# A change to a kernel

A Trainium2 kernel in raw Bass. Each change is traced through the code before it is run; then its result is given, and at the end why.

## The inputs

From the reference program:

~~~python
kernel_name = 'mk_xattn_ffn_d4_seqx_r8_913e8e'
~~~

The reference program's inputs, by name, type and shape:

~~~text
x: float32 [8, 256, 128]
ctx_1024: float32 [8, 64, 128]
L0_xattn_Wq: float32 [128, 128]
L0_xattn_Wkv: float32 [128, 16]
L0_xattn_Wo: float32 [128, 128]
L0_ffn_norm_g: float32 [128]
L0_ffn_norm_b: float32 [128]
L0_ffn_slot_g: float32 [128]
L0_ffn_slot_b: float32 [128]
L0_ffn_scale: float32 [1]
L0_ffn_slot_embeds: float32 [16, 64, 128]
L0_ffn_Wg: float32 [16, 128, 256]
L0_ffn_bg: float32 [16, 256]
L0_ffn_Wu: float32 [16, 128, 256]
L0_ffn_bu: float32 [16, 256]
L0_ffn_Wd: float32 [16, 256, 128]
L0_ffn_bd: float32 [16, 128]
L1_xattn_w_sim: float32 [384]
L1_xattn_b_sim: float32 [1]
L1_xattn_W_qv: float32 [512, 128]
L1_xattn_b_qv: float32 [128]
L1_ffn_gate_w: float32 [64, 128]
L1_ffn_gate_bias: float32 [64]
L1_ffn_Wg: float32 [64, 88, 128]
L1_ffn_Wu: float32 [64, 88, 128]
L1_ffn_Wd: float32 [64, 128, 88]
L1_ffn_Sg: float32 [176, 128]
L1_ffn_Su: float32 [176, 128]
L1_ffn_Sd: float32 [128, 176]
L2_xattn_Wq_w: float32 [128, 128]
L2_xattn_Wq_b: float32 [128]
L2_xattn_Wk_w: float32 [128, 128]
L2_xattn_Wk_b: float32 [128]
L2_xattn_Wv_w: float32 [128, 128]
L2_xattn_Wv_b: float32 [128]
L2_ffn_router_w: float32 [8, 128]
L2_ffn_w1: float32 [128, 1536]
L2_ffn_w2: float32 [1536, 128]
L3_xattn_Wk: float32 [128, 128]
L3_xattn_Wv: float32 [128, 128]
L3_xattn_bv: float32 [128]
L3_xattn_Wq: float32 [128, 128]
L3_xattn_bq: float32 [128]
L3_xattn_Wo: float32 [128, 128]
L3_xattn_bo: float32 [128]
L3_ffn_w1: float32 [512, 128]
L3_ffn_conv_w: float32 [512, 1, 3]
L3_ffn_conv_b: float32 [512]
L3_ffn_w2: float32 [128, 512]
~~~

## The kernel

This version passes the check below. Parts that the changes do not touch are left out, as marked.

~~~python
from contextlib import ExitStack
import concourse.bass as bass
from concourse import mybir
ALU = mybir.AluOpType
ACT = mybir.ActivationFunctionType
AX = mybir.AxisListType
F32 = mybir.dt.float32
BF16 = mybir.dt.bfloat16
F32R = mybir.dt.float32r
P = 128
B, N, D = 8, 256, 128
C = 64
T = B * N
# ... lines 14 to 40 left out
def build_program(nc, A, out):
    with ExitStack() as ctx:
# ... lines 43 to 92 left out
        xall = xw[:, 0:2 * T].rearrange("p (h t) -> p h t", h=2)
# ... lines 94 to 148 left out
        slotsT = carve(E0, B, S0)
# ... lines 150 to 276 left out
        xh_hi = sem("xh_hi")
        xh_lo = sem("xh_lo")
# ... lines 279 to 322 left out
        slots_sb = sem("slots_sb")
        eg_ready = sem("eg_ready")
        eu_ready = sem("eu_ready")
# ... lines 326 to 408 left out
        def later(step, k):
            return not isinstance(step, int) or step >= k
# ... lines 411 to 418 left out
        def norm_half(q, half):
            return xall[:, half, 512 * q:512 * q + 512]
# ... lines 421 to 424 left out
        def logit_part(b, c0, n):
            return PT[:, c0:c0 + n, bass.ds(b * N, N)]
        def shift_row(b):
            return xn[:, bass.ds(b * TB, TB), :].rearrange("p a n -> p (a n)")
# ... lines 429 to 459 left out
        def _(sp):
# ... lines 461 to 482 left out
            def load_egu(e, k, free):
                sp.wait_ge(wgu_lo, free)
                sp.dma_start(egu[:, k, :], A["egu"][bass.ds(e, 1), :, :].rearrange("a p n -> (a p) n")).then_inc(egu_in[k], 16)
            def load_edn(e, k, free):
                sp.wait_ge(ed_ready, free)
                sp.dma_start(edn[:, k, :], A["edn"][bass.ds(e, 1), :, :].rearrange("a p n -> (a p) n")).then_inc(edn_in[k], 16)
# ... lines 489 to 502 left out
            def load_gu(c, k, free):
                sp.wait_ge(wgu_lo, free + STEPS0)
                sp.dma_start(w1gu(k), A["w1"][bass.ds(c, 1), :, 0:2 * P].rearrange("a p n -> (a p) n")).then_inc(egu_in[k], 16)
            def load_dn(c, k, free):
                sp.wait_ge(wdn_lo, free)
                sp.dma_start(w1dn(k), A["w1"][bass.ds(c, 1), :, 2 * P:3 * P].rearrange("a p n -> (a p) n")).then_inc(edn_in[k], 16)
# ... lines 509 to 531 left out
        def _(pool):
# ... lines 533 to 560 left out
            def ln_power(L, g):
                s = slice(4 * g, 4 * g + 4)
                pool.wait_ge(ln_var, NG * L + g + 1)
                if applied_by_act(L, g):
                    pool.tensor_tensor(stats[:, s, 0], wide(zero[:, :], 4), mv[:, s, 0], ALU.subtract)
# ... lines 566 to 572 left out
                if applied_behind(L, g):
# ... lines 574 to 578 left out
                    then(pool.tensor_tensor(xn[:, s, :], X[:, s, :], wide(mv[:, s, 0:1], 4, D), ALU.subtract))
                    pool.tensor_tensor(xn[:, s, :], xn[:, s, :], wide(rstd[:, s].unsqueeze(2), 4, D), ALU.mult).then_inc(ln_xn, 1)
            def gate_up0_low(n, k, f):
                pool.wait_ge(wgu_hi, n + 1)
                pool.tensor_tensor(wgu_pair(f, 1), egu_part(k, f), wgu_pair(f, 0).bitcast(F32), ALU.subtract).then_inc(wgu_lo, 1)
            def experts0_low():
                gate_up0_low(0, 0, 0)
                def shifted(b, j):
# ... lines 587 to 589 left out
                    pool.tensor_tensor(part, part, wide(shift_row(b).unsqueeze(1), 2, N), ALU.subtract).then_inc(pt_shifted, 1)
                def expert_pair(i, last=False):
                    for k in range(2):
                        for f in range(2):
# ... lines 594 to 596 left out
                            if later(i, 1):
# ... lines 598 to 605 left out
            def gate_up1_low(c, slot):
                pool.wait_ge(wgu_hi, c + 1 + STEPS0)
                pool.tensor_tensor(wgu[:, slot, 1, :], w1gu(slot), wgu[:, slot, 0, :].bitcast(F32), ALU.subtract).then_inc(wgu_lo, 1)
            def down1_low(c, slot):
                pool.wait_ge(wdn_hi, c + 1)
                pool.tensor_tensor(wdn[:, slot, 1, :], w1dn(slot), wdn[:, slot, 0, :].bitcast(F32), ALU.subtract).then_inc(wdn_lo, 1)
            def hidden1_low(n, s):
                pool.wait_ge(hh_hi, n + 1)
                pool.tensor_tensor(hh[:, s % 4, 1, :], h1[:, s % 2, :], hh[:, s % 4, 0, :].bitcast(F32), ALU.subtract).then_inc(hh_lo, 1)
            def experts1_low():
# ... lines 616 to 620 left out
                for q in range(NG):
                    r = slice(4 * q, 4 * q + 4)
                    pool.wait_ge(rw_done, q + 1)
                    pool.tensor_copy(rw[:, r, 1, :], rw[:, r, 0, :]).then_inc(rw_twice, 1)
                for g in range(NG):
                    pool.wait_ge(sd_sb, g + 1)
                    r = slice(4 * g, 4 * g + 4)
                    pool.tensor_tensor(X[:, r, :], X[:, r, :], oT[:, 512 * g:512 * g + 512].rearrange("p (t d) -> p t d", t=4), ALU.add)
                def chunk_group(j, last=False):
                    for s in range(4 * RG):
# ... lines 631 to 634 left out
                        if later(j, 1) or s:
# ... lines 636 to 643 left out
            def hidden2_low(n):
                pool.wait_ge(hh_hi, DONE1 + n + 1)
                pool.tensor_tensor(hh[:, n % 4, 1, :], h2[:, n % 2, :], hh[:, n % 4, 0, :].bitcast(F32), ALU.subtract).then_inc(hh_lo, 1)
            def w2_low(part):
                c = slice(NC2 // 2 * part, NC2 // 2 * (part + 1))
                pool.wait_ge(wgu_hi, STEPS0 + NC1 + 1 + part)
                pool.tensor_tensor(w2r[:, 1, c], w2all[:, c], w2r[:, 0, c].bitcast(F32), ALU.subtract).then_inc(wgu_lo, 1)
# ... lines 651 to 653 left out
            def quantised_norm():
                def scaled(g):
                    s = slice(4 * g, 4 * g + 4)
                    pool.wait_ge(qi_done, 2 * g + 1)
                    pool.tensor_tensor(qa[:, s, :], xn[:, s, :], wide(qs3[:, s].unsqueeze(2), 4, D), ALU.mult).then_inc(ln_rstd, 1)
                for g in range(NG):
                    s = slice(4 * g, 4 * g + 4)
# ... lines 661 to 663 left out
                    then(pool.tensor_tensor(xn[:, s, :], X[:, s, :], wide(mv[:, s, 0:1], 4, D), ALU.subtract))
                    pool.tensor_tensor(xn[:, s, :], xn[:, s, :], wide(rstd[:, s].unsqueeze(2), 4, D), ALU.mult).then_inc(ln_xn, 1)
                    scaled(g)
            for L in range(LAYERS):
# ... lines 668 to 675 left out
                if L == 0:
# ... lines 677 to 698 left out
                    then(pool.tensor_tensor(slot_n, slot_raw, wide(srstd[:, 2, :].unsqueeze(2), ES // P, D), ALU.subtract))
# ... lines 700 to 708 left out
                if L == 1:
# ... lines 710 to 716 left out
                    pool.wait_ge(xh_lo, E0)
# ... lines 718 to 741 left out
                if L == 5:
                    pool.wait_ge(ln_xn, NG * 5 + NG)
                    for g in range(NG):
                        r = slice(512 * g, 512 * g + 512)
                        pool.wait_ge(xh_hi, E0 + NG + g + 1)
                        pool.tensor_tensor(norm_half(g, 1), xnT[:, r], norm_half(g, 0).bitcast(F32), ALU.subtract).then_inc(xh_lo, 1)
                    pool.wait_ge(rw_done, NG + 1)
                    w2_low(1)
                    experts2_low()
                if L == 6:
                    for k in range(3):
                        pool.wait_ge(w3_hi, k + 1)
                        pool.tensor_tensor(hh[:, k, 1, :], w3f[:, k, :], hh[:, k, 0, :].bitcast(F32), ALU.subtract).then_inc(w3_lo, 1)
        @block.scalar
        def _(act):
            def copy(dst, src):
                return act.activation(dst, src, ACT.Copy)
            def load_table(func):
                act.activation(unused[:, :], epst[:, 0:1], func)
            def ln_evac_group(L, g):
                act.wait_ge(ln_tp, NG * L + g + 1)
                dst = xnT[:, 512 * g:512 * g + 512]
                if L == 1:
                    ins = act.activation(dst, bank(LN_BANKS[1][g]), ACT.Identity, scale=cols[:, COL["norm_g"]:COL["norm_g"] + 1],
                                         bias=cols[:, COL["norm_b"]:COL["norm_b"] + 1])
                else:
                    ins = copy(dst, bank(ln_bank(L, g)))
                ins.then_inc(ln_xnT, 1)
            def ln_evac(L):
                for g in range(NG):
                    ln_evac_group(L, g)
            act.wait_ge(kv_mm, 1)
            copy(krep, bank(5)).then_inc(krep_done, 1)
            def token_rows(g):
                act.wait_ge(ln_tp, g + 1)
                copy(xnT[:, 512 * g:512 * g + 512], bank(4)).then_inc(ln_xnT, 1)
            def queries(g):
                act.wait_ge(q_mm, g + 1)
                act.activation(qT[:, 512 * g:512 * g + 512], bank(4), ACT.Copy, scale=float(HD) ** -0.5).then_inc(q_sb, 1)
            def weight_rows(u):
                act.wait_ge(et_ready, u + 1)
                if u >= 2:
                    act.wait_ge(av_ready, u - 1)
                copy(simET[:, u % 2, :], psum[:, 4:6, :].rearrange("p a n -> p (a n)")).then_inc(et_sb, 1)
            token_rows(0)
            queries(0)
            for t in range(NT + 3):
                g = (t + 2) // 4
                if t == 1:
                    act.wait_ge(kv_mm, 2)
                    act.wait_ge(consts, 2)
                    vps = psum[:, 6, 256:256 + B * HD].rearrange("p (b d) -> p b d", b=B)
                    for par in range(2):
                        for r in range(2):
                            at = 16 * par + HD * r
                            last = copy(vstrip[C * r:C * r + C, :, par, at:at + HD], vps[C * r:C * r + C])
                    last.then_inc(vstrip_done, 1)
                if t % 4 == 2 and t < NT - 2:
                    token_rows(g)
                    queries(g)
                if 1 <= t <= NT:
                    weight_rows(t - 1)
                if t < NT:
                    act.wait_ge(sim_used, t + 1)
                    if t >= 2:
                        act.wait_ge(et_ready, t - 1)
                    act.activation(simE[:, t % 2, :], simS[:, t % 2].rearrange("p h k -> p (h k)"), ACT.Exp).then_inc(exp_done, 1)
                if t == NT:
                    act.wait_ge(se_n, 2)
                    for g in range(2):
                        act.wait_ge(se_tp, g + 1)
                        act.activation(seT[:, 512 * g:512 * g + 512], bank(g), ACT.Identity, scale=slot_gs[:, 0:1], bias=slot_gs[:, 1:2])\
                            .then_inc(se_T, 1)
                    for g in range(2):
                        ln_evac_group(1, g)
            def bexp(k):
                act.wait_ge(bmax_done, k + 1)
                if k >= 4:
                    act.wait_ge(bT_ready, k - 3)
                for c in range(2):
                    last = act.activation(qb[:, k % 4, c, :], logit_part(k // 4, 2 * (k % 4) + c, 1).rearrange("p a n -> p (a n)"), ACT.Exp, scale=-1.0,
                                          bias=nmB[:, k % 4, c:c + 1], accum_out=sumB[:, k % 4, c:c + 1])
                last.then_inc(bexp_done, 1)
            def gate_up0_high(n, i, k, f):
                act.wait_ge(egu_in[k], i * 16 + 16)
                if later(n, 2):
                    act.wait_ge(eu_ready, n - 1)
                copy(wgu_pair(f, 0), egu_part(k, f)).then_inc(wgu_hi, 1)
            def slots_evac(b, hf):
                act.wait_ge(slots_mm, 2 * b + hf + 1)
                act.activation(slotsT[:, 8 * hf:8 * hf + 8, b, :], bank(6 + hf).rearrange("p (e s) -> p e s", s=S0), ACT.Identity,
                               scale=cols[:, COL["norm_g"]:COL["norm_g"] + 1], bias=cols[:, COL["norm_b"]:COL["norm_b"] + 1])\
                    .then_inc(slots_sb, 1)
            bexp(0)
            bexp(1)
            bexp(2)
            for q in range(4 * B + 2):
                if q + 3 < 4 * B:
                    bexp(q + 3)
                if q in (4, 14):
                    ln_evac_group(1, 2 if q == 4 else NG - 1)
                if q == 4 * B - 4:
                    gate_up0_high(0, 0, 0, 0)
                if q == 4 * B - 2:
                    load_table(ACT.Gelu)
                if q >= 4 and q % 4 == 1:
                    slots_evac(q // 4 - 1, 1)
                if q % 4 == 3 and q < 4 * B:
                    slots_evac(q // 4, 0)
            def gelu(n, e, f):
                act.wait_ge(eg_ready, n + 1)
                if later(n, 2):
# ... lines 854 to 859 stand in the diff
                    act.wait_ge(eoT_tp[1], pairs_out)
                act.activation(eoT[:, :, k, :], bank(4 + k).rearrange("p (b s) -> p b s", s=S0), ACT.Identity,
                               bias=ebias[:, bass.ds(e, 1), 4:5].rearrange("p a b -> p (a b)")).then_inc(eo_sb, 1)
            def row_evac(b):
                act.wait_ge(least_mm, b * 2 + 2)
                copy(shift_row(b), psum[:, 7, N:2 * N]).then_inc(row_sb, 1)
            def combine_exp(t):
                act.wait_ge(pt_shifted, 4 * (t // TB) + 4)
                part = PT[:, :, P * t:P * t + P]
                act.activation(part, part, ACT.Exp, scale=-1.0).then_inc(pt_sb, 1)
            def eo_low(c):
                act.wait_ge(eoT_tp[0], c + 1)
                copy(eo[:, bass.ds(c, 1), 0:4, 0:D].rearrange("p a b o -> p (a b) o"), bank(6).rearrange("p (b o) -> p b o", o=D)).then_inc(eo_tok[0], 1)
            def expert_pair(i, last=False):
                for k in range(2):
                    for f in range(2):
                        n = i * 4 + (2 * k + f)
                        if f == 0:
                            gate_up0_high(n + 1, i, k, 1)
                        elif k == 0:
                            gate_up0_high(n + 1, i, 1, 0)
# ... lines 881 to 886 stand in the diff
                            eo_low(i - 2)
                row_evac(i)
            expert_pair(0)
            expert_pair(1)
            with act.Fori(2, E0 // 2 - 1) as i:
                expert_pair(i)
            expert_pair(E0 // 2 - 1, True)
            load_table(ACT.Exp)
            eo_evac(E0 - 2, 0, E0 // 2 - 1)
            eo_evac(E0 - 1, 1)
            combine_exp(0)
            eo_low(E0 // 2 - 2)
            eo_low(E0 // 2 - 1)
            for t in range(1, NT):
                combine_exp(t)
            def sim_rows(q):
                act.wait_ge(simT_mm, q + 2)
                act.activation(simT[:, q, :], psum[:, q % 2, 0:N], ACT.Identity, bias=dw2T[:, q:q + 1]).then_inc(simT_sb, 1)
            ln_evac_group(2, 0)
            act.wait_ge(simT_mm, 1)
            act.activation(dw2T, psum[:, 0, 0:B // 2], ACT.Identity, bias=scal[:, 1:2]).then_inc(simT_sb, 1)
            act.wait_ge(simT_sb, 1)
            sim_rows(0)
            ln_evac_group(2, 1)
            sim_rows(1)
            ln_evac_group(2, 2)
            sim_rows(2)
            ln_evac_group(2, 3)
            sim_rows(3)
            for hf in range(2):
                act.wait_ge(sim_sub, hf + 1)
                act.activation(e1[:, 8 * hf:8 * hf + 8, :], s1[:, 8 * hf:8 * hf + 8, :], ACT.Exp).then_inc(sim_exp, 1)
            act.wait_ge(bt_max, 1)
            act.activation(bt[0:B, :], psum[0:B, 7, 0:N], ACT.Exp, bias=bsm[0:B, 0:1], accum_out=bsm[0:B, 1:2]).then_inc(bt_exp, 1)
            for hf in range(2):
                act.wait_ge(aT_tp, hf + 1)
                copy(aT[:, 2 * hf:2 * hf + 2, :], bank(4 + hf).rearrange("p (q n) -> p q n", q=2)).then_inc(aT_sb, 1)
            act.wait_ge(bt_tp, 2)
            copy(btT, psum[:, 7, 256:256 + TB * B]).then_inc(btT_sb, 1)
            for g in range(NG):
                act.wait_ge(hq_mm, g + 1)
                copy(hq_part(hqT, g), bank(HQ_BANKS[g]).rearrange("p (q n) -> p q n", q=2)).then_inc(hq_sb, 1)
            act.wait_ge(hc_mm, 1)
            copy(hcT, psum[:, 7, 288:288 + B]).then_inc(hc_sb, 1)
            for g in range(NG):
                r = slice(512 * g, 512 * g + 512)
                act.wait_ge(ln_tp, NG * 3 + g + 1)
                copy(xnT[:, r], bank(LN_BANKS[3][g])).then_inc(ln_xnT, 1)
                copy(norm_half(g, 0), bank(LN_BANKS[3][g])).then_inc(xh_hi, 1)
            act.wait_ge(x_done, 3 * NT)
            for hf in range(2):
                act.wait_ge(rl_mm, hf + 1)
                act.activation(sc1[:, 8 * hf:8 * hf + 8, :], bank(hf).rearrange("p (t e) -> p t e", e=E1), ACT.Sigmoid).then_inc(rl_sig, 1)
            def gate_up1_high(c, slot, loaded):
                act.wait_ge(egu_in[slot], loaded)
                if later(c, 2):
                    act.wait_ge(up_ready, c * NG - NG)
                copy(wgu[:, slot, 0, :], w1gu(slot)).then_inc(wgu_hi, 1)
            def down1_high(c, slot, loaded):
                act.wait_ge(edn_in[slot], loaded)
                if later(c, 2):
                    act.wait_ge(down_done, c * NG - NG)
                copy(wdn[:, slot, 0, :], w1dn(slot)).then_inc(wdn_hi, 1)
            def silu1(n, k):
                act.wait_ge(gate_ready, n + 1)
                if later(n, 2):
                    act.wait_ge(prod_done, n - 1)
                act.activation(sil[:, k, :], bank(k), ACT.Silu).then_inc(nl_done, 1)
            def hidden1_high(n, s):
                act.wait_ge(hid_done, n + 1)
                if later(n, 4):
                    act.wait_ge(down_done, n - 3)
                copy(hh[:, s % 4, 0, :], h1[:, s % 2, :]).then_inc(hh_hi, 1)
            gate_up1_high(0, 0, 8 * E0 + 16)
            down1_high(0, 0, 8 * E0 + 16)
            act.wait_ge(pool_made, 2)
            copy(selr[:, :, :], sel1)
            for m in range(2 * NG):
                act.wait_ge(sg_ready, m + 1)
                act.activation(silS[0:I1, m, :], psum[0:I1, 3 + m % 2, :], ACT.Silu)
                copy(uS[0:I1, m, :], psum[0:I1, 5 + m % 2, :]).then_inc(sil_s, 1)
            for g in range(NG):
                act.wait_ge(sd_ready, g + 1)
                copy(oT[:, 512 * g:512 * g + 512], bank(SD_BANKS[g])).then_inc(sd_sb, 1)
            silu1(0, 0)
            silu1(1, 1)
            for q in range(NG):
                act.wait_ge(rw_tp, q + 1)
                copy(rwr[:, 512 * q:512 * q + 512], bank(4 + q)).then_inc(rwr_hi, 1)
            for k in range(2 * RG):
                act.wait_ge(rb_mm, 2 * k + 1)
                copy(rwb[:, k // 2, 1024 * (k % 2):1024 * (k % 2) + 512], bank(4 + 2 * (k % 2))).then_inc(rb_sb[0], 1)
            def chunk_group1(j, last=False):
                for s in range(4 * RG):
                    if later(j, 1) or s >= 2:
# ... lines 982 to 984 left out
                    if later(j, 1) or s:
# ... lines 986 to 994 left out
            for q in range(NG):
# ... lines 996 to 998 left out
                copy(oT[:, 512 * q:512 * q + 512], bank(4 + q)).then_inc(o1_done, 1)
# ... lines 1000 to 1009 left out
            def pairs_evac(n, hf):
                act.wait_ge(e2_tp, 2 * n + hf + 1)
                copy(e2T[:, 512 * hf:512 * hf + 512], bank(PAIRS_T[n] + hf)).then_inc(e2_sb, 1)
            def values_evac(to, hf, count, k):
                act.wait_ge(v2_mm, count)
                copy(to[:, B // 2 * hf:B // 2 * (hf + 1), :].rearrange("p b d -> p (b d)"), bank(k)).then_inc(v2_sb, 1)
            def w2_high(part):
                c = slice(NC2 // 4 * part, NC2 // 4 * (part + 1))
                return copy(w2r[:, 0, c], w2all[:, c])
# ... lines 1019 to 1025 left out
            copy(kq2, bank(6)).then_inc(qk2_sb, 1)
# ... lines 1027 to 1045 left out
            copy(k3T, bank(6)).then_inc(qk2_sb, 1)
# ... lines 1047 to 1050 left out
            copy(kq3, bank(4)).then_inc(qk2_sb, 1)
            def tokens5(g):
                r = slice(512 * g, 512 * g + 512)
                act.wait_ge(ln_tp, NG * 5 + g + 1)
                copy(xnT[:, r], bank(LN_BANKS[5][g])).then_inc(ln_xnT, 1)
            def tokens5_high(g):
                copy(norm_half(g, 0), bank(LN_BANKS[5][g])).then_inc(xh_hi, 1)
# ... lines 1058 to 1073 left out
            def hidden2_high(n):
# ... lines 1075 to 1077 left out
                copy(hh[:, n % 4, 0, :], h2[:, n % 2, :]).then_inc(hh_hi, 1)
            def row2(k):
                act.wait_ge(rb_mm, NG * RG + k + 1)
                copy(cB[:, k // NG, 512 * (k % NG):512 * (k % NG) + 512], bank(4 + k % NG)).then_inc(rb_sb[0], 1)
            act.wait_ge(rw_tp, NG + 2)
            copy(cT[0:3 * E2, 1024:2048], bank(7).bitcast(BF16)[0:3 * E2, :]).then_inc(rw_sb[1], 1)
# ... lines 1084 to 1090 left out
            for q in range(NG):
# ... lines 1092 to 1094 left out
                copy(o2T[:, 512 * q:512 * q + 512], bank(4 + q)).then_inc(o2_sb, 1)
            def weights3_high(k):
                copy(hh[:, k, 0, :], w3f[:, k, :]).then_inc(w3_hi, 1)
# ... lines 1098 to 1111 left out
            copy(cbias, conv_bias).then_inc(w3_hi, 1)
# ... lines 1113 to 1120 left out
            def token_high(g):
                act.wait_ge(xq_tp, g + 1)
                copy(padded(0, g), bank(2 + g % 2).rearrange("p (b n) -> p b n", b=2)).then_inc(xq_hi, 1)
# ... lines 1124 to 1137 left out
            def integers_in(u):
                q, ks = STEPS3[u]
                c = slice(NC3 * ks[0], NC3 * (ks[-1] + 1))
# ... lines 1141 to 1143 left out
                copy(giT[:, q % 2, c].rearrange("p c n -> p (c n)"), step_bank(u).bitcast(BF16)[:, P * c.start:P * c.stop]).then_inc(gi_sb, 1)
# ... lines 1145 to 1184 left out
        def _(dve):
# ... lines 1186 to 1190 left out
            def ln_stats(L, g):
# ... lines 1192 to 1205 left out
                s = slice(4 * g, 4 * g + 4)
# ... lines 1207 to 1210 left out
            def ln_apply(L, g):
# ... lines 1212 to 1214 left out
                for t in range(4 * g, 4 * g + 4):
                    last = dve.tensor_scalar(xn[:, t, :], X[:, t, :], mv[:, t, 0:1], rstd[:, t:t + 1], ALU.subtract, ALU.mult)
# ... lines 1217 to 1227 left out
            def norm_low(L, g):
                dve.wait_ge(xh_hi, E0 + NG * (L // 2 - 1) + g + 1)
                dve.tensor_tensor(norm_half(g, 1), bank(LN_BANKS[L][g]), norm_half(g, 0).bitcast(F32), ALU.subtract).then_inc(xh_lo, 1)
            def output_groups(L, base):
                for g in range(NG):
                    r = slice(4 * g, 4 * g + 4)
# ... lines 1234 to 1236 left out
                    if g >= 1 and not applied_behind(L, g - 1) and not applied_by_act(L, g - 1):
                        ln_apply(L, g - 1)
            def token_scales(g):
                r = slice(4 * g, 4 * g + 4)
                dve.wait_ge(ln_xn, NG * 7 + g + 1)
                then(dve.tensor_reduce(am3[:, r], xn[:, r, :], AX.X, ALU.max, apply_absolute_value=True))
                then(dve.tensor_scalar(rs3[:, r], am3[:, r], 1.0 / 127.0, 1e-5 / 127.0, ALU.mult, ALU.max))
                dve.reciprocal(qs3[:, r], rs3[:, r]).then_inc(qi_done, 1)
            def token_integers(g):
                r = slice(4 * g, 4 * g + 4)
                dve.wait_ge(ln_rstd, NG * 7 + g + 1)
                then(dve.tensor_scalar(qa[:, r, :], qa[:, r, :], MAGIC, MAGIC + 127.0, ALU.add, ALU.min))
                dve.tensor_scalar(qa[:, r, :], qa[:, r, :], MAGIC - 128.0, MAGIC, ALU.max, ALU.subtract).then_inc(qi_done, 1)
            def token_low(g):
                dve.wait_ge(xq_hi, g + 1)
                dve.tensor_tensor(padded(1, g), bank(2 + g % 2).rearrange("p (b n) -> p b n", b=2), padded(0, g).bitcast(F32), ALU.subtract)\
                    .then_inc(xq_lo, 1)
            ln_stats(0, 0)
            ln_apply(0, 0)
            dve.wait_ge(krep_done, 1)
            dve.wait_ge(consts, 2)
            dve.tensor_tensor(kbd[:, 0], wide(krep[:, 0:C].unsqueeze(1), H0 // 2, C),
                              wide(rowmask[:, :].unsqueeze(2), H0 // 2, C), ALU.mult).then_inc(kbd_done[0], 1)
            ln_stats(0, 1)
            def bmax(k):
                dve.wait_ge(bl_ready, k + 1)
                if k >= 4:
                    dve.wait_ge(bexp_done, k - 3)
                for c in range(2):
                    last = dve.tensor_tensor_reduce(
                        out=logit_part(k // 4, 2 * (k % 4) + c, 1).rearrange("p a n -> p (a n)"), in0=psum[:, k % 3, N * c:N * c + N],
                        in1=wide(zero[:, :], N), scale=-1.0, scalar=3.0e38, op0=ALU.add, op1=ALU.min,
                        accum_out=nmB[:, k % 4, c:c + 1])
                last.then_inc(bmax_done, 1)
            for t in range(NT + 3):
                if t < NT:
                    dve.wait_ge(sim_ready, t + 1)
                    sim = psum[:, 2 * (t % 2):2 * (t % 2) + 2, :].rearrange("p a (h k) -> p (a h) k", k=C)
                    then(dve.tensor_reduce(mx0[:, t % 2, :], sim, AX.X, ALU.max))
                    if t >= 2:
                        dve.wait_ge(exp_done, t - 1)
                    dve.tensor_tensor(simS[:, t % 2], sim, wide(mx0[:, t % 2, :].unsqueeze(2), H0, C), ALU.subtract).then_inc(sim_used, 1)
                if t in (0, 2):
                    ln_stats(0, 2 + t // 2)
                if t == 5:
                    dve.wait_ge(w_slots, 16 * N_SLOTS)
                    dve.tensor_scalar(slot_gs[:, :], cols[:, COL["slot_g"]:COL["slot_g"] + 2], scal[:, 0:1], None, ALU.mult).then_inc(se_n, 1)
                if 2 <= t <= NT + 1:
                    u = t - 2
                    dve.wait_ge(av_ready, u + 1)
                    then(dve.reciprocal(rden0, psum[:, 6, P:2 * P]))
                    dve.tensor_tensor(y0T[:, u % 2, :], psum[:, 6, 0:P], rden0, ALU.mult).then_inc(y_ready, 1)
                if t >= 3:
                    u = t - 3
                    dve.wait_ge(out_ready, u + 1)
                    dve.tensor_tensor(X[:, u, :], X[:, u, :], psum[:, 7, 0:D], ALU.add).then_inc(x_done, 1)
                    norm_behind(1, u)
                if t == NT + 1:
                    bmax(0)
            def brec(k):
                dve.wait_ge(bexp_done, k + 1)
                if k >= 4:
                    dve.wait_ge(bnorm_done, k - 3)
                dve.reciprocal(recB[:, k % 4, :], sumB[:, k % 4, :]).then_inc(brec_done, 1)
            def qt_evac(b, j):
                k = 4 * b + j
                dve.wait_ge(bT_ready, k + 1)
                if b >= 1:
                    dve.wait_ge(slots_mm, 2 * b - 1 + j // 2)
                dve.tensor_copy(qt[:, :, N * j:N * j + N], bank(4 + j % 2).rearrange("p (a n) -> p a n", a=TB)).then_inc(qt_sb, 1)
            bmax(1)
            brec(0)
            bmax(2)
            for q in range(4 * B):
                if q + 1 < 4 * B:
                    brec(q + 1)
                qt_evac(q // 4, q % 4)
                if q + 3 < 4 * B:
                    bmax(q + 3)
                if q == 4:
                    ln_stats(1, NG - 1)
# ... lines 1318 to 1330 stand in the diff
                if later(n, 2):
                    dve.wait_ge(ed_ready, n - 1)
                dve.scalar_tensor_tensor(h0[:, f, :], bank(2 + f), ebias[:, bass.ds(e, 1), 2 + f:3 + f].rearrange("p a b -> p (a b)"),
                                         gel[:, f, :], ALU.add, ALU.mult).then_inc(h0_done, 1)
            def eo_high(c):
                dve.wait_ge(eoT_tp[1], c + 1)
                dve.tensor_copy(eo[:, bass.ds(c, 1), 4:8, 0:D].rearrange("p a b o -> p (a b) o"), bank(7).rearrange("p (b o) -> p b o", o=D)).then_inc(eo_tok[1], 1)
            def least_logits(b):
                dve.tensor_tensor(least, logit_part(b, 0, 4), logit_part(b, 4, 4), ALU.min).then_inc(least_done, 1)
                dve.wait_ge(least_done, b * 4 + 1)
                dve.tensor_tensor(least[:, 0:2], least[:, 0:2], least[:, 2:4], ALU.min).then_inc(least_done, 1)
                dve.wait_ge(least_done, b * 4 + 2)
                dve.tensor_tensor(least1, least[:, 0, :], least[:, 1, :], ALU.min).then_inc(least_done, 1)
            def shift(b):
                dve.wait_ge(least_mm, b * 2 + 1)
                dve.tensor_reduce(shiftA, psum[:, 7, 0:N].rearrange("p (a n) -> p a n", a=TB), AX.X, ALU.min).then_inc(least_done, 1)
            def expert_pair(i, last=False):
                for k in range(2):
                    for f in range(2):
                        n = i * 4 + (2 * k + f)
                        hidden0(n, i * 2 + k, f)
# ... lines 1352 to 1358 stand in the diff
                            eo_high(i - 2)
            dve.wait_ge(slots_sb, 2 * B - 1)
            slot_halves(0, 0)
            slot_halves(1, 1)
            dve.wait_ge(slots_mm, 2 * B)
            least_logits(0)
            expert_pair(0)
            expert_pair(1)
            with dve.Fori(2, E0 // 2 - 1) as i:
                expert_pair(i)
            expert_pair(E0 // 2 - 1, True)
            eo_high(E0 // 2 - 2)
            eo_high(E0 // 2 - 1)
            both = (w1f[:, :], w2f[:, :, :].rearrange("p c o -> p (c o)"))
            def weight_sums():
                dve.wait_ge(w_rest, 16 * (len(REST) + 1))
                for k in range(2):
                    last = dve.tensor_reduce(wsum[:, k:k + 1], both[k], AX.X, ALU.add, apply_absolute_value=True)
                last.then_inc(wsum_done, 1)
            def weight_scales():
                dve.wait_ge(wsum_mm, 1)
                then(dve.tensor_scalar(wm, psum[:, 1, 0:2], 1.0 / (D * HID3), 1e-5, ALU.mult, ALU.max))
                dve.reciprocal(wr, wm).then_inc(wq_done, 1)
            def integer_weights(part):
                k = part % 2
                if part < 2:
                    dve.wait_ge(wq_done, 1)
                    dve.tensor_scalar(both[k], both[k], wr[:, k:k + 1], MAGIC, ALU.mult, ALU.add).then_inc(wq_done, 1)
                elif part < 4:
                    dve.wait_ge(wq_done, k + 2)
                    dve.tensor_scalar(both[k], both[k], MAGIC + 1.0, MAGIC - 1.0, ALU.min, ALU.max).then_inc(wq_done, 1)
                elif part == 4:
                    dve.wait_ge(wq_done, 4)
                    dve.tensor_scalar(both[0], both[0], MAGIC, wm[:, 0:1], ALU.subtract, ALU.mult).then_inc(wq_done, 1)
            def layer3_weights(part):
                dve.wait_ge(wq_done, 6)
                if part < 3:
                    dve.wait_ge(conv_in, 32)
                    dve.tensor_tensor(w3f[:, part, :], both[0], convB[:, part, :], ALU.mult).then_inc(wq_done, 1)
                else:
                    dve.tensor_scalar(w2q.rearrange("p c o -> p (c o)"), both[1], MAGIC, None, ALU.subtract).then_inc(w3_made, 1)
            for t in range(NT):
                if t == NT // 2:
                    weight_sums()
                dve.wait_ge(comb_ready, t + 1)
                then(dve.reciprocal(rinvA[:, t:t + 1], psum[:, 2 + t % 4, D:D + 1]))
                dve.scalar_tensor_tensor(X[:, t, :], psum[:, 2 + t % 4, 0:D], rinvA[:, t:t + 1], X[:, t, :], ALU.mult, ALU.add)\
                    .then_inc(x_done, 1)
                norm_behind(2, t)
                if t == 1:
                    dve.wait_ge(w_rest, 16 * (len(REST) + 1))
                    dve.tensor_scalar(cw, ctxT[:, :], cols[:, COL["w_sim3"]:COL["w_sim3"] + 1], cols[:, COL["w_sim1"]:COL["w_sim1"] + 1],
                                      ALU.mult, ALU.add).then_inc(cw_done, 1)
                if t == 11:
                    weight_scales()
            for hf in range(2):
                r = slice(8 * hf, 8 * hf + 8)
                sim = bank(2 + hf).rearrange("p (t j) -> p t j", j=C)
                dve.wait_ge(sim_mm, hf + 1)
                then(dve.tensor_reduce(mx1[:, r], sim, AX.X, ALU.max))
                dve.tensor_copy(mx1b.rearrange("p (a q r) -> p q a r", a=TB, q=B // 2)[:, 2 * hf:2 * hf + 2],
                                mx1[:, r].rearrange("p (q a r) -> p q a r", q=2, a=TB))
                dve.tensor_tensor(s1[:, r, :], sim, wide(mx1[:, r].unsqueeze(2), 8, C), ALU.subtract).then_inc(sim_sub, 1)
            for hf in range(2):
                r = slice(8 * hf, 8 * hf + 8)
                dve.wait_ge(sim_exp, hf + 1)
                then(dve.tensor_reduce(den1[:, r], e1[:, r, :], AX.X, ALU.add))
                then(dve.reciprocal(rden1[:, r], den1[:, r]))
                dve.tensor_tensor(e1n[:, r, :], e1[:, r, :], wide(rden1[:, r].unsqueeze(2), 8, C), ALU.mult).then_inc(e1_norm, 1)
                if hf == 0:
                    dve.wait_ge(bt_tp, 1)
                    dve.tensor_reduce(bsm[0:B, 0:1], psum[0:B, 7, 0:N], AX.X, ALU.max, negate=True).then_inc(bt_max, 1)
            dve.wait_ge(bt_exp, 1)
            then(dve.reciprocal(bsm[0:B, 2:3], bsm[0:B, 1:2]))
            dve.tensor_scalar(btn[0:B, :], bt[0:B, :], bsm[0:B, 2:3], None, ALU.mult).then_inc(bt_norm, 1)
            for g in range(NG):
                dve.wait_ge(hq_sb, g + 1)
                dve.tensor_tensor(hq_part(xhT, g), hq_part(hqT, g), hq_part(xnT, g), ALU.mult).then_inc(xh_done, 1)
            def folded(b):
                if b == 0:
                    dve.wait_ge(hc_sb, 1)
                dve.scalar_tensor_tensor(wfold[:, b, :], wqv[:, 3, :], hcT[:, b:b + 1], wqv[:, 0, :], ALU.mult, ALU.add).then_inc(wfold_done, 1)
            folded(0)
            folded(1)
            dve.wait_ge(xbias_done, 1)
            for t in range(NT):
                dve.wait_ge(qv_ready, t + 1)
# ... lines 1446 to 1449 left out
            def routing():
                for hf in range(2):
                    r = slice(8 * hf, 8 * hf + 8)
# ... lines 1453 to 1462 left out
                for k in (2, 1):
                    x0, x1, y = slice(at, at + k), slice(at + k, at + 2 * k), slice(at + 2 * k, at + 3 * k)
# ... lines 1465 to 1490 left out
                for q in range(NG):
                    r = slice(4 * q, 4 * q + 4)
# ... lines 1493 to 1496 left out
            for q in range(NG):
                r = slice(512 * q, 512 * q + 512)
                dve.wait_ge(rwr_hi, q + 1)
                dve.tensor_tensor(rwr[E1:P, r], psum[E1:P, 4 + q, :], rwr[E1:P, r].bitcast(F32), ALU.subtract).then_inc(rwr_lo, 1)
# ... lines 1501 to 1504 left out
            def hidden1(n, s):
                k, own = s % 2, slice(512 * (s % 4), 512 * (s % 4) + 512)
# ... lines 1507 to 1510 left out
                if later(n, 2):
# ... lines 1512 to 1526 left out
            def softmax(n, hf):
                r = slice(8 * hf, 8 * hf + 8)
# ... lines 1529 to 1531 left out
                dve.tensor_tensor(s2[:, r, :], sim, wide(mx2[:, r].unsqueeze(2), 8, C), ALU.subtract).then_inc(sim_sub, 1)
            def denominators(n, hf):
                r = slice(8 * hf, 8 * hf + 8)
# ... lines 1535 to 1551 left out
            def two_best(hf):
                ts, r = range(8 * hf, 8 * hf + 8), slice(8 * hf, 8 * hf + 8)
# ... lines 1554 to 1570 left out
            then(dve.tensor_tensor(cw2, cw2, cpk[:, :, 0:E2], ALU.subtract))
            then(dve.tensor_copy(cpk[:, :, E2:2 * E2], cw2))
            then(dve.tensor_tensor(cw2, cw2, cpk[:, :, E2:2 * E2], ALU.subtract))
# ... lines 1574 to 1610 left out
            dve.tensor_tensor(cbias[C:P], conv_bias[C:P], cbias[C:P].bitcast(F32), ALU.subtract).then_inc(cb_lo, 1)
# ... lines 1612 to 1624 left out
            def quant_scale(u):
                q, ks = STEPS3[u]
                r = slice(2 * q + ks[0], 2 * q + ks[-1] + 1)
# ... lines 1628 to 1632 left out
            def integers(u):
# ... lines 1634 to 1639 left out
                dve.tensor_scalar(gi[:, q % 2, NC3 * ks[0]:NC3 * (ks[-1] + 1)].rearrange("p c n -> p (c n)"), own.rearrange("p t n -> p (t n)"),
                                  MAGIC - 128.0, MAGIC, ALU.max, ALU.subtract).then_inc(gi_done, 1)
# ... lines 1642 to 1675 left out
        def _(pe):
# ... lines 1677 to 1685 left out
            def ln_transpose(L, g):
# ... lines 1687 to 1698 left out
                if L == 3 and g == 3:
                    pe.wait_ge(ln_xnT, NG * L + 1)
                    pe.wait_ge(xh_lo, 1 + E0)
# ... lines 1702 to 1715 left out
            def similarities(t):
# ... lines 1717 to 1721 left out
                for r in range(2):
                    own = slice(C * r, C * r + C)
# ... lines 1724 to 1729 left out
            def values(u):
# ... lines 1731 to 1736 left out
                for k, w in enumerate((vstrip[:, b], ostrip)):
                    for par in range(2):
                        for j in range(4):
                            own, at = slice(32 * j, 32 * j + 32), P * (2 * j + par)
# ... lines 1741 to 1825 left out
            def slots_part(b, hf, a):
                if a == 0:
                    pe.wait_ge(qt_sb, 4 * b + 2 * hf + 2)
                    if b:
                        pe.wait_ge(slots_sb, 2 * (b - 1) + hf + 1)
# ... lines 1831 to 1847 left out
            def gate_up0(n, k, f):
                slots_e = slice(512 * k, 512 * k + 512)
                pe.wait_ge(wgu_lo, n + 1)
                if later(n, 2):
                    pe.wait_ge(gelu_done, n - 1)
                product(bank(f), lambda h: wgu[:, f, h, 0:P], lambda h: xall[:, h, slots_e]).then_inc(eg_ready, 1)
                if later(n, 2):
                    pe.wait_ge(h0_done, n - 1)
                product(bank(2 + f), lambda h: wgu[:, f, h, P:2 * P], lambda h: xall[:, h, slots_e]).then_inc(eu_ready, 1)
# ... lines 1857 to 1863 left out
            def least_T(b):
                pe.wait_ge(least_done, b * 4 + 3)
                if not later(b, 1):
                    pe.wait_ge(slots_sb, 2 * B)
                if later(b, 2):
# ... lines 1869 to 1877 left out
            def outputs_T(c):
# ... lines 1879 to 1881 left out
                for hf in range(2):
                    if later(c, 1):
# ... lines 1884 to 1887 left out
            def expert_pair(i):
                for k in range(2):
                    pe.wait_ge(xh_lo, i * 2 + (k + 1))
                    for f in range(2):
                        n = i * 4 + (2 * k + f)
                        gate_up0(n, k, f)
                        if later(i, 1) or k:
                            starts = f == 0 and (later(i, 2) or (later(i, 1) and k == 1))
# ... lines 1896 to 1900 left out
                if later(i, 1):
# ... lines 1902 to 1979 left out
            def attended(b):
                q, r = b // 2, b % 2
                pe.wait_ge(aT_sb, q // 2 + 1)
                own = slice(C * r, C * r + C)
# ... lines 1984 to 2025 left out
            def gate_up1(n, s, slot):
                q, k = s % 4, s % 2
                if later(n, 2):
                    pe.wait_ge(nl_done, n - 1)
                product(bank(k), lambda h: wgu[:, slot, h, 0:P], lambda h: norm_half(q, h)).then_inc(gate_ready, 1)
                if later(n, 2):
# ... lines 2032 to 2076 left out
            for m in range(2 * NG):
                if m == 0:
                    pe.wait_ge(xh_lo, NG + E0)
# ... lines 2080 to 2125 left out
            def attend(n, L, t, vals):
                b, own = t // TB, slice(C * (t % TB), C * (t % TB) + C)
# ... lines 2128 to 2182 left out
            pe.wait_ge(xh_hi, E0 + NG + 1)
            def up2(n):
# ... lines 2185 to 2189 left out
                else:
                    pe.wait_ge(xh_lo, E0 + NG + q + 1)
# ... lines 2192 to 2411 left out
~~~

## The check

Each version is built for the chip and then run in the instruction-level simulator with its race detector on. The run must end, and the outputs must be finite and agree with the reference within bounds. A version can fail by a data race, a semaphore race, a deadlock, NaN or inf, wrong values, a read of memory that it has not written, or a refusal by the build. The simulator fills memory that was never written with NaN and refuses most reads of bytes that still belong to an earlier tile.

## Change 1, to the kernel above

~~~diff
--- before.py
+++ after.py
@@ -854,6 +854,9 @@
                     act.wait_ge(h0_done, n - 1)
                 act.activation(gel[:, f, :], bank(f), ACT.Gelu, bias=ebias[:, bass.ds(e, 1), f:f + 1].rearrange("p a b -> p (a b)"))\
                     .then_inc(gelu_done, 1)
+            def slot_high(e, k):
+                act.wait_ge(eu_ready, e * 2 - 2)
+                copy(xall[:, 0, 512 * k:512 * k + 512], slotsT[:, bass.ds(e, 1), :, :].rearrange("p a b s -> p (a b s)")).then_inc(xh_hi, 1)
             def eo_evac(e, k, pairs_out=None):
                 act.wait_ge(ed_ready, e * 2 + 2)
                 if pairs_out is not None:
@@ -881,6 +884,8 @@
                         elif not last:
                             gate_up0_high(n + 1, i + 1, 0, 0)
                         gelu(n, i * 2 + k, f)
+                        if f and not last:
+                            slot_high(i * 2 + (k + 2), k)
                         if f == 0 and later(i, 1):
                             eo_evac(i * 2 + (k - 2), k, i - 1 if k == 0 and later(i, 2) else None)
                         if f == 0 and k == 0 and later(i, 2):
@@ -1318,13 +1323,16 @@
                 if q == 10:
                     ln_apply(1, NG - 1)
             def slot_halves(e, k):
-                if later(e, 2):
-                    dve.wait_ge(eu_ready, e * 2 - 2)
                 slots_e = slotsT[:, bass.ds(e, 1), :, :].rearrange("p a b s -> p (a b s)")
                 r = slice(512 * k, 512 * k + 512)
                 dve.tensor_copy(xall[:, 0, r], slots_e).then_inc(xh_hi, 1)
                 dve.wait_ge(xh_hi, e + 1)
                 dve.tensor_tensor(xall[:, 1, r], slots_e, xall[:, 0, r].bitcast(F32), ALU.subtract).then_inc(xh_lo, 1)
+            def slot_low(e, k):
+                r = slice(512 * k, 512 * k + 512)
+                dve.wait_ge(xh_hi, e + 1)
+                dve.tensor_tensor(xall[:, 1, r], slotsT[:, bass.ds(e, 1), :, :].rearrange("p a b s -> p (a b s)"), xall[:, 0, r].bitcast(F32),
+                                  ALU.subtract).then_inc(xh_lo, 1)
             def hidden0(n, e, f):
                 dve.wait_ge(eu_ready, n + 1)
                 dve.wait_ge(gelu_done, n + 1)
@@ -1352,7 +1360,7 @@
                         if f and k == 0:
                             shift(i)
                         if f and not last:
-                            slot_halves(i * 2 + (k + 2), k)
+                            slot_low(i * 2 + (k + 2), k)
                         if f == 0 and k and not last:
                             least_logits(i + 1)
                         if f == 0 and k == 0 and later(i, 2):
~~~

### Trace

1. The diff, hunk by hunk.
 - Hunk 1 adds `slot_high(e, k)` on the scalar engine: waits `eu_ready >= 2e-2`, reads `slotsT`, writes `xall[:, 0, 512k:512k+512]`, increments `xh_hi`.
 - Hunk 2 calls it in the scalar `expert_pair` after `gelu`, when `f and not last`, with e = 2i+k+2.
 - Hunk 3 removes the `eu_ready` wait from the vector `slot_halves` and adds `slot_low(e, k)`: waits `xh_hi >= e+1`, writes `xall[:, 1, r]`, increments `xh_lo`.
 - Hunk 4 calls `slot_low` where `slot_halves` stood in the vector `expert_pair`.

2. Counts. `slotsT = carve(E0, B, S0)` is evacuated as `8*hf:8*hf+8` for two halves, so E0 is 16. `slot_halves(0, 0)` and `slot_halves(1, 1)` stay on the vector engine: two increments of `xh_hi`. The scalar engine adds e = 2, 3 in pair 0, e = 4, 5 in pair 1, pairs 2 to 6 up to e = 15, and none in pair 7. The total is 16. `xh_lo` also ends at 16. The later waits `E0 + NG + ...` and `1 + E0` hold their numbers.

3. Operands. The `Copy` goes SBUF to SBUF, which the scalar engine may do; `norm_half(g, 0)`, the same tensor `xall`, is already written by scalar `copy`. The source slice was read by the vector engine with the same `bass.ds(e, 1)`. The low half subtracts whatever high half was actually stored, so the sum is kept. `eu_ready` is used on this engine already, in `gate_up0_high`. No operand is refused.

4. Does the high copy overwrite bytes that PE still reads? Expert e-2 uses n = 2e-4 and 2e-3. Each `gate_up0` runs the gate product, then the up product, and increments `eu_ready`. `eu_ready >= 2e-2` means both n are complete: e = 2 needs 2, e = 9 needs 16, e = 15 needs 28. Matmuls complete in program order, so both products of both n are past. The earlier vector read of that half in the low subtraction precedes `xh_lo`, on which PE waited with `pe.wait_ge(xh_lo, i * 2 + (k + 1))`. No write-after-read hazard remains.

5. The removed wait guarded `xall[:, 1, r]` too. `slot_low` now relies on `xh_hi >= e+1`. For e = 2 that is 3: two vector increments and one scalar one, and the scalar one follows `eu_ready >= 2`. For e = 9 it is 10, requiring the eighth scalar increment, which is e = 9 itself. The write is covered transitively. The remaining `slot_halves` calls have e = 0 and 1, where `later(e, 2)` was false, so nothing is lost there.

6. Is `slotsT` complete before the scalar read? Scalar `slots_evac` wrote it, and issue order alone is no visibility claim. For e = 2 the chain runs back through `eu_ready`, PE's `xh_lo` wait, and the vector `slots_sb >= 2B-1` = 15, which covers every evacuation of experts 0 to 7. Experts 8 to 15 need the sixteenth: `least_T(0)` has `pe.wait_ge(slots_sb, 2 * B)`, and vector `shift(0)` waits on its result before the `hidden0` calls that gate later products. This is closed by then.

7. Can the new wait deadlock? At n = 1 the scalar engine has done `gelu(1)`, and PE's up product for n < 2 has no `h0_done` wait. At n = 4i+2k+1 the threshold is n+1. PE's up product n needs `h0_done >= n-1`, so `hidden0(n-2)`, which needs `gelu_done >= n-1`; that `gelu` is earlier on the scalar queue. The `slot_low` preceding on the vector queue needs only an earlier scalar copy. At e = 15, n = 27 the same holds. No printed line forms a cycle.

8. `xh_hi` now has two incrementing engines for the expert slots. Which waits can a foreign increment meet? The vector `slot_halves(1, 1)` does its copy with increment, then `dve.wait_ge(xh_hi, e + 1)`, which is 2. The intended increments are e = 0 and e = 1. The first scalar one is `slot_high(2, 0)`, gated by `eu_ready >= 2`.

9. What precedes that `eu_ready` value? Both its n belong to k = 0, and PE there waits only `xh_lo >= 1`, plus `wgu_lo >= 1` and 2. `xh_lo` = 1 comes from `slot_halves(0, 0)`. `gelu(0)` and `gelu(1)` skip their `h0_done` waits, since `later(n, 2)` is false. `gate_up0_high(1, 0, 0, 1)` waits only for `egu_in`. So nothing printed makes this first scalar increment follow the vector increment for e = 1 or the wait at 2.

10. Consequence. With `xh_hi` at 1 from e = 0, the scalar increment may raise it to 2 while the e = 1 copy is still in flight. The vector wait is then met by a different increment, and the subtraction reads `xall[:, 0, 512:1024]` unproven. The Trainium skill states, on the Vector engine page, that a same-engine read-after-write needs a semaphore, so that wait is not decorative. In time the copy is much shorter than PE's products, but order, not time, is what the detector tests.

11. Could unseen lines close it? `least_T` waits for `least_done >= 3`, which follows `slot_halves(1, 1)` on the vector engine. If it were called between `gate_up0(0)` and `gate_up0(1)` for i = 0, the order would exist. Its call site is left out, so this stays undecided; the printed branch after `gate_up0` runs only for `later(i, 1) or k`.

12. Later waits. `slot_high(3, 1)` comes after `gelu(3)` with `h0_done >= 2`, so the vector engine is past the wait at 2. From then on only the scalar engine increments, in queue order, and e+1 names one increment. Only the first handover is exposed.

13. Weighing: counts, operands, data hazards and progress hold. The one open place is the handover of `xh_hi` from vector to scalar at e = 1 and 2. On the printed lines a semaphore race is expected there, unless the omitted `least_T` call sits early enough on PE to order it.

Verdict before the run: it fails with a semaphore race (chance of passing: 42 in 100).

### Result

The version failed with a semaphore race.

~~~text
SemaphoreRace: Activation (I-1314) increments semaphore 119:xh_hi from 2 to 3 and is not ordered after DVE (I-3157)'s wait for it >= 2, which can be met by DVE (I-3155) (incremented it to 2) and also by this update: on hardware the wait may pass after either.
~~~

## Trying a fix

Steps 8 to 10 found it: Activation's update from 2 to 3 is `slot_high(2, 0)`; DVE's wait for 2 and its update to 2 belong to `slot_halves(1, 1)`. The repair can order that first scalar copy after this wait, or after the increments that it counted; the later `xh_lo` increment to 2 proves the wait.

~~~diff
--- before.py
+++ after.py
@@ -856,4 +856,6 @@
                     .then_inc(gelu_done, 1)
             def slot_high(e, k):
+                if not later(e, 3):
+                    act.wait_ge(xh_lo, 2)
                 act.wait_ge(eu_ready, e * 2 - 2)
                 copy(xall[:, 0, 512 * k:512 * k + 512], slotsT[:, bass.ds(e, 1), :, :].rearrange("p a b s -> p (a b s)")).then_inc(xh_hi, 1)
~~~

`xh_lo` reaches 2 only after the vector wait at 2, so the scalar update to 3 follows that wait; later scalar updates follow in queue order. No count changes. The vector engine needs `slots_sb` at 15 for this, and the scalar engine has issued all sixteen evacuations beforehand, so no cycle is visible. What remains is a fault hidden behind the first, such as an ordering of `slotsT` or `xall` that rests on left-out lines. Chance of passing: 88 in 100.

The patched version passed the check.

The run confirms that waiting for `xh_lo` at 2 orders the handover and that no second fault lay behind it in the check; the patched version was not run on a chip. The patch cures the fault. The repair did not have to follow the wait itself: ordering the scalar copy after the two vector increments that the wait counted would also satisfy the rule. The patch gives up one overlap: the scalar copy for e = 2 can no longer run beside the low subtraction for e = 1. The change otherwise stays whole, and no other printed place needs mending.

## Why change 1 failed

The rule behind the message: an increment that a `>=` wait did not count, but that could meet it in place of one that it counted, must be ordered after that wait, or after the increments that the wait counted. The original kernel was safe because the vector engine made all the `xh_hi` increments of the expert slots, each wait standing in the same queue before the next increment.

On a chip, an early pass would leave the subtraction behind a same-engine write without its semaphore, which the skill measured as stale for a tail read. Whether the scalar engine, four products and two Gelus later, could arrive that soon is not run.

The trace in hindsight. The verdict before the run was right, and steps 8 to 10 decided it. Recounted, 2 vector and 14 scalar increments make 16, and the thresholds 2, 16 and 28 for e = 2, 9 and 15 hold. Step 11 left open whether the omitted `least_T` call orders the pair; the message settles that it does not. Step 6 rested partly on left-out lines: the `least_mm` increment behind `shift(0)` is not printed. Step 12's claim that only the first handover is exposed holds by `h0_done >= 2`, and it fits the patched version, which passed with a wait added for e = 2 alone.

To carry over. When part of a semaphore's increments moves to another engine, take each wait fed by the old engine and the first increment from the new one, and look for a chain that orders that increment after the wait, or after the increments that the wait counted.
